# Softmax denominators carried to the output scaling by a small transpose and a DRAM broadcast, with a separate expert accumulator

A Trainium2 kernel in raw Bass, reviewed for correctness before it was run.

## The reference

~~~python
import numpy as np
import jax
import jax.numpy as jnp
def _softmax(x, axis=-1):
    return jax.nn.softmax(x, axis=axis)
def _gelu(x):
    return jax.nn.gelu(x, approximate=True)
def _silu(x):
    return jax.nn.silu(x)
def _sigmoid(x):
    return jax.nn.sigmoid(x)
def _layernorm(x, axis=-1, eps=1e-05):
    m = jnp.mean(x, axis=axis, keepdims=True)
    v = jnp.var(x, axis=axis, keepdims=True)
    return (x - m) / jnp.sqrt(v + eps)
def _scatter_add(tgt, idx, src, axis=0):
    return tgt.at[idx].add(src)
def _segment_sum(src, seg, n):
    return jax.ops.segment_sum(src, seg, n)
kernel_name = 'mk_prb_d1_jaxref_r8_336b27'
def setup_inputs(seed: int=0):
    np.random.seed(seed)
    _w = jnp.asarray
    def _L0_attn_setup():
        import jax, jax.numpy as jnp
        import numpy as np
        EPS = 1e-06
        def _rmsnorm(x, scale):
            var = jnp.mean(jnp.square(x), axis=-1, keepdims=True)
            return x * jax.lax.rsqrt(var + EPS) * scale
        key = jax.random.key(seed)
        ks = jax.random.split(key, 6)
        B, S, D, H, Dh = (2, 256, 128, 16, 64)
        x = jax.random.normal(ks[0], (B, S, D), dtype=jnp.float32)
        norm_scale = jnp.ones((D,), dtype=jnp.float32)
        wq = jax.random.normal(ks[1], (D, H, Dh), dtype=jnp.float32) / np.sqrt(D)
        wk = jax.random.normal(ks[2], (D, H, Dh), dtype=jnp.float32) / np.sqrt(D)
        wv = jax.random.normal(ks[3], (D, H, Dh), dtype=jnp.float32) / np.sqrt(D)
        w_out = jax.random.normal(ks[4], (H, Dh, D), dtype=jnp.float32) / np.sqrt(H * Dh)
        b_out = jnp.zeros((D,), dtype=jnp.float32)
        return {'x': x, 'norm_scale': norm_scale, 'wq': wq, 'wk': wk, 'wv': wv, 'w_out': w_out, 'b_out': b_out}
    _L0_attn_in = _L0_attn_setup()
    def _L0_ffn_setup():
        import jax, jax.numpy as jnp
        import numpy as np
        EMB, HID, E, TOPK = (128, 512, 8, 2)
        key = jax.random.key(seed)
        ks = jax.random.split(key, 10)
        s = 0.02
        return {'x': jax.random.normal(ks[0], (4, 256, EMB), jnp.float32), 'rw1': s * jax.random.normal(ks[1], (EMB, HID), jnp.float32), 'rb1': jnp.zeros((HID,), jnp.float32), 'rw2': s * jax.random.normal(ks[2], (HID, E), jnp.float32), 'rb2': jnp.zeros((E,), jnp.float32), 'w1': s * jax.random.normal(ks[3], (E, EMB, HID), jnp.float32), 'b1': jnp.zeros((E, HID), jnp.float32), 'w2': s * jax.random.normal(ks[4], (E, HID, EMB), jnp.float32), 'b2': jnp.zeros((E, EMB), jnp.float32)}
    _L0_ffn_in = _L0_ffn_setup()
    _d = {'L0_attn_x': _L0_attn_in['x'], 'L0_attn_norm_scale': _L0_attn_in['norm_scale'], 'L0_attn_wq': _L0_attn_in['wq'], 'L0_attn_wk': _L0_attn_in['wk'], 'L0_attn_wv': _L0_attn_in['wv'], 'L0_attn_w_out': _L0_attn_in['w_out'], 'L0_attn_b_out': _L0_attn_in['b_out'], 'L0_ffn_rw1': _L0_ffn_in['rw1'], 'L0_ffn_rb1': _L0_ffn_in['rb1'], 'L0_ffn_rw2': _L0_ffn_in['rw2'], 'L0_ffn_rb2': _L0_ffn_in['rb2'], 'L0_ffn_w1': _L0_ffn_in['w1'], 'L0_ffn_b1': _L0_ffn_in['b1'], 'L0_ffn_w2': _L0_ffn_in['w2'], 'L0_ffn_b2': _L0_ffn_in['b2']}
    _x0 = _d['L0_attn_x']
    _d['L0_attn_x'] = jax.random.normal(jax.random.fold_in(jax.random.key(seed), 1), (16, 512, 128), dtype=_x0.dtype)
    del _x0
    return _d
def reference(L0_attn_x, L0_attn_norm_scale, L0_attn_wq, L0_attn_wk, L0_attn_wv, L0_attn_w_out, L0_attn_b_out, L0_ffn_rw1, L0_ffn_rb1, L0_ffn_rw2, L0_ffn_rb2, L0_ffn_w1, L0_ffn_b1, L0_ffn_w2, L0_ffn_b2):
    def _L0_attn_ref(x, norm_scale, wq, wk, wv, w_out, b_out):
        import jax, jax.numpy as jnp
        import numpy as np
        EPS = 1e-06
        def _rmsnorm(x, scale):
            var = jnp.mean(jnp.square(x), axis=-1, keepdims=True)
            return x * jax.lax.rsqrt(var + EPS) * scale
        dtype = x.dtype
        softmax_dtype = jnp.float32
        h = _rmsnorm(x, norm_scale)
        q = jnp.einsum('bsd,dhe->bshe', h, wq)
        k = jnp.einsum('bsd,dhe->bshe', h, wk)
        v = jnp.einsum('bsd,dhe->bshe', h, wv)
        head_dim = q.shape[-1]
        scale = head_dim ** (-0.5)
        q = (q * scale).astype(softmax_dtype)
        kf = k.astype(softmax_dtype)
        weights = jnp.einsum('bqhd,bkhd->bhqk', q, kf)
        weights = jax.nn.softmax(weights, axis=-1).astype(dtype)
        new_vals = jnp.einsum('bhqk,bkhd->bqhd', weights, v).astype(dtype)
        out = jnp.einsum('bqhe,hed->bqd', new_vals, w_out) + b_out
        return out
    def _L0_ffn_ref(x, rw1, rb1, rw2, rb2, w1, b1, w2, b2):
        import jax, jax.numpy as jnp
        import numpy as np
        EMB, HID, E, TOPK = (128, 512, 8, 2)
        B, S, D = x.shape
        logits = jax.nn.silu(jnp.einsum('bsd,dh->bsh', x, rw1) + rb1)
        logits = jnp.einsum('bsh,he->bse', logits, rw2) + rb2
        k_logits, k_index = jax.lax.top_k(logits, TOPK)
        k_prob = jax.nn.softmax(k_logits, axis=-1)
        xf = x.reshape(B * S, D)
        k_index_f = k_index.reshape(B * S, TOPK)
        k_prob_f = k_prob.reshape(B * S, TOPK)
        out = jnp.zeros_like(xf)
        for e in range(E):
            we = jnp.sum(jnp.where(k_index_f == e, k_prob_f, 0.0), axis=-1)
            h = jax.nn.silu(xf @ w1[e] + b1[e]) @ w2[e] + b2[e]
            out = out + we[:, None] * h
        return out.reshape(B, S, D)
    x = L0_attn_x
    xn = _layernorm(x, axis=-1)
    x = x + _L0_attn_ref(xn, L0_attn_norm_scale, L0_attn_wq, L0_attn_wk, L0_attn_wv, L0_attn_w_out, L0_attn_b_out) + _L0_ffn_ref(xn, L0_ffn_rw1, L0_ffn_rb1, L0_ffn_rw2, L0_ffn_rb2, L0_ffn_w1, L0_ffn_b1, L0_ffn_w2, L0_ffn_b2)
    return x
_drawn_inputs = setup_inputs
def setup_inputs(seed=0):
    import zlib
    import numpy as np
    out = dict(_drawn_inputs(seed))
    spreads = {'L0_attn_norm_scale': (1.0, 0.2),
     'L0_attn_b_out': (0.0, 0.1),
     'L0_ffn_rb1': (0.0, 0.277),
     'L0_ffn_rb2': (0.0, 0.1),
     'L0_ffn_b1': (0.0, 0.46),
     'L0_ffn_b2': (0.0, 0.1)}
    factors = {}
    for name, (base, spread) in spreads.items():
        noise = np.random.default_rng([zlib.crc32(name.encode()), seed]).standard_normal(out[name].shape)
        drawn = base * np.exp(spread * noise) if base else spread * noise
        out[name] = jnp.asarray(drawn.astype(out[name].dtype))
    for name, factor in factors.items():
        out[name] = (out[name] * factor).astype(out[name].dtype)
    return out
~~~

## The kernel before

This version passed the check below.

~~~python
from contextlib import ExitStack
import numpy as np
import concourse.bass as bass
from concourse import mybir
F32 = mybir.dt.float32
F32R = mybir.dt.float32r
ALU = mybir.AluOpType
ACT = mybir.ActivationFunctionType
AX = mybir.AxisListType
P = 128
D = 128
S = 512
H = 16
DH = 64
HP = H // 2
QT = S // P
E = 8
HID = 512
NC = HID // P
SLOTS = H * QT
LAG = 6
NP = 8
NX = 2
BIG = 1.0e30
FILL = [1, 3, 4, 5, 7, 8, 10, 11]
LEAD = 3
VALUES = [5, 7, 9, 11]
WEIGH = [8, 10, 13, 16, 20, 24, 28]
class Queues:
    def __init__(self):
        self.items = {"pe": [], "dve": [], "act": [], "pool": [], "sp": []}
        self.count = {}
        self.value = {}
    def add(self, engine, make, needs=(), name=None, step=1, sem=None):
        key = None
        if name is not None:
            key = sem or (engine + "_" + name[0])
            self.count[key] = self.count.get(key, 0) + step
            self.value[name] = (key, self.count[key])
        self.items[engine].append((make, [self.value[n] for n in needs if n is not None], key, step))
    def emit(self, engine, eng, sems):
        seen = {}
        for make, needs, key, step in self.items[engine]:
            for sem, value in needs:
                if seen.get(sem, 0) < value:
                    eng.wait_ge(sems[sem], value)
                    seen[sem] = value
            ins = make(eng)
            if key is not None:
                ins.then_inc(sems[key], step)
def block_kernel(nc, x, wq, wk, wv, wout, ns, bout, rw1, rb1, rw2, rb2, w1, b1, w2, b2, ident, lower, pick, out):
    NB = x.shape[0] // S
    q = Queues()
    with ExitStack() as ctx:
        def sb(name, shape, dt=F32):
            return ctx.enter_context(nc.sbuf_tensor(name, shape, dt))
        xin = sb("xin", [P, NX, QT, D])
        idn = sb("idn", [P, P])
        low = sb("low", [P, E * E])
        WQ = [sb("WQhi", [P, H * DH], F32R), sb("WQlo", [P, H * DH], F32R)]
        WK = [sb("WKhi", [P, H * DH], F32R), sb("WKlo", [P, H * DH], F32R)]
        WV = [sb("WVhi", [P, H * DH], F32R), sb("WVlo", [P, H * DH], F32R)]
        R1 = [sb("R1hi", [P, HID], F32R), sb("R1lo", [P, HID], F32R)]
        W1 = [sb("W1hi", [P, E * HID], F32R), sb("W1lo", [P, E * HID], F32R)]
        W2 = sb("W2hi", [P, E * NC * D], F32R)
        W2L = sb("W2lo", [P, 2, NC * D], F32R)
        WO = sb("WO", [P, HP, D])
        R2 = sb("R2", [P, NC, 32])
        RB2 = sb("RB2", [P, 1])
        PICK = sb("PICK", [P, E])
        RB1 = sb("RB1", [P, NC])
        B1 = sb("B1", [P, E * NC])
        NS = sb("NS", [P, 1])
        BB = sb("BB", [E, D])
        BO = sb("BO", [P, 1])
        bn = sb("bn", [P, QT, 6])
        mv = sb("mv", [P, QT, 2])
        lnt = sb("lnt", [P, 4, QT])
        sqi = sb("sqi", [P, 2 * QT])
        sqo = sb("sqo", [P, 2 * QT])
        XT = [sb("XThi", [P, S], F32R), sb("XTlo", [P, S], F32R)]
        HT = [sb("HThi", [P, S], F32R), sb("HTlo", [P, S], F32R)]
        V = sb("V", [P, QT, H * DH])
        QS = sb("QS", [P, 4, S], F32R)
        KS = sb("KS", [P, 4, 2, S], F32R)
        PR = sb("PR", [P, NP, S])
        rows = PR[:, 0:2].rearrange("p k (t d) -> p k t d", t=QT)
        C1 = PR[:, 2, 0:QT * E * E].rearrange("p (t a b) -> p t a b", t=QT, a=E)
        C2 = PR[:, 2, QT * E * E:2 * QT * E * E].rearrange("p (t a b) -> p t a b", t=QT, a=E)
        LG4 = PR[:, 3, :]
        NM = sb("NM", [P, 8])
        junk = sb("junk", [1, 4])
        RS = sb("RS", [P, 2, QT, H])
        RI = sb("RI", [P, 2, QT, 2])
        RX = sb("RX", [P, QT, P])
        RB = sb("RB", [P, S])
        PT = sb("PT", [P, 4, QT, S])
        OT = sb("OT", [P, HP, S])
        HS = PT[:, 0:2].rearrange("p a b s -> p (a b) s")
        WEB = PT[:, 2:4].rearrange("p a b s -> p (a b) s")
        HH = [(QS[:, 2, :], QS[:, 3, :]), (KS[:, 2, 0, :], KS[:, 2, 1, :]), (KS[:, 3, 0, :], KS[:, 3, 1, :])]
        LG = sb("LG", [P, QT, E])
        gt = PR[:, 3, 0:8 * QT * E].rearrange("p (k t e) -> p k t e", k=8, t=QT)
        gm = sb("gm", [P, 2, QT])
        WE = sb("WE", [P, 2, QT, E])
        WET = RB[0:E, :]
        acc = RX
        whole = acc[:].rearrange("p t d -> p (t d)")
        w2_lo = nc.dram_tensor("w2_lo", (E, P, NC * D), F32, kind="Internal").ap()
        we_rows = nc.dram_tensor("we_rows", (E, S), F32, kind="Internal").ap()
        bank = [ctx.enter_context(nc.psum_tensor(f"bank{i}", [P, 512], F32)) for i in range(8)]
        SR, TR, GB, OB, MB = [0, 1, 2], [3, 4], 5, 6, 7
        XR = TR + [OB]
        freed = {}
        turn = {"S": 0, "T": 0, "X": 0}
        def ring(name, banks):
            b = banks[turn[name] % len(banks)]
            turn[name] += 1
            return b
        add = q.add
        xv = x.rearrange("(b t p) d -> b p t d", t=QT, p=P)
        ov = out.rearrange("(b t p) d -> b p t d", t=QT, p=P)
        def load(name, dst, src):
            add("sp", lambda e: e.dma_start(dst, src), name=("load", name), step=16, sem="load_" + name)
        def load_x(b):
            add("sp", lambda e: e.dma_start(xin[:, b % NX], xv[b]),
                needs=[("st", b - NX)] if b >= NX else [],
                name=("x", b), step=16, sem=f"x_{b % NX}")
        wq_s = PT[:, 0, 0:2].rearrange("p a b -> p (a b)")
        wk_s = PT[:, 1, 0:2].rearrange("p a b -> p (a b)")
        wv_s = PT[:, 2, 0:2].rearrange("p a b -> p (a b)")
        r1_s = PT[:, 3, 0]
        def stage(n):
            src = (w1 if n < E else w2)[:, n % E * 512:(n % E + 1) * 512]
            add("sp", lambda e: e.dma_start(OT[:, 4 + n % 4, :], src), needs=[split_name(n - 4)] if n >= 4 else [],
                name=("stage", n), step=16, sem=f"stage_{n % 4}")
        def split_name(n):
            return ("wlo", "w1" if n < E else "w2", n % E)
        load_x(0)
        load("id", idn[:], ident)
        load("ns", NS[:], ns)
        load("wq", wq_s, wq)
        load("wk", wk_s, wk)
        load("wv", wv_s, wv)
        load("r1", r1_s, rw1)
        for n in range(4):
            stage(n)
        if NB > 1:
            load_x(1)
        load("low", low[:], lower)
        load("r2", R2[:].rearrange("p a b -> p (a b)"), rw2)
        load("rb2", RB2[:], rb2)
        load("rb1", RB1[:], rb1)
        load("b1", B1[:], b1)
        load("wo", WO[:].rearrange("p a b -> p (a b)"), wout)
        load("b2", BB[0:E, :], b2)
        load("bo", BO[:], bout)
        load("pick", PICK[:], pick)
        def stats(b, part=None):
            if part is None:
                for k in range(8):
                    stats(b, k)
            elif part == 0:
                for t in range(QT):
                    add("dve", lambda e, t=t: e.bn_stats(bn[:, t, :], xin[:, b % NX, t, :]),
                        needs=[("x", b), ("ln", b - 1, "mv") if b else None], name=("ln", b, "bn"))
            elif part == 1:
                for t in range(QT):
                    add("dve", lambda e, t=t: e.bn_aggr(mv[:, t, :], bn[:, t, :]),
                        needs=[("ln", b, "bn"), ("rows", b - 1) if b else None], name=("ln", b, "mv"))
            elif part == 2:
                add("dve", lambda e: e.tensor_scalar(lnt[:, 0, :], mv[:, :, 1], 1e-5, None, ALU.add),
                    needs=[("ln", b, "mv")], name=("ln", b, "a"))
            elif part == 3:
                add("dve", lambda e: e.reciprocal(sqi[:, 0:QT], lnt[:, 0, :]),
                    needs=[("ln", b, "a"), ("sqrt", b - 1) if b else None], name=("ln", b, "ra"))
            elif part == 4:
                add("dve", lambda e: e.tensor_tensor(lnt[:, 1, :], mv[:, :, 1], sqi[:, 0:QT], ALU.mult),
                    needs=[("ln", b, "ra")], name=("ln", b, "ms"))
            elif part == 5:
                add("dve", lambda e: e.tensor_scalar(lnt[:, 2, :], lnt[:, 1, :], 1e-6, None, ALU.add),
                    needs=[("ln", b, "ms")], name=("ln", b, "mse"))
            elif part == 6:
                add("dve", lambda e: e.reciprocal(lnt[:, 3, :], lnt[:, 2, :]),
                    needs=[("ln", b, "mse")], name=("ln", b, "rm"))
            else:
                add("dve", lambda e: e.tensor_tensor(sqi[:, QT:2 * QT], lnt[:, 3, :], sqi[:, 0:QT], ALU.mult),
                    needs=[("ln", b, "rm")], name=("ln", b, "rr"))
        def roots(b):
            add("act", lambda e: e.activation(sqo[:], sqi[:], ACT.Sqrt),
                needs=[("ln", b, "rr"), ("rows", b - 1) if b else None], name=("sqrt", b))
        def make_rows(b, ks=(1, 0)):
            for k in ks:
                for t in range(QT):
                    add("dve", lambda e, k=k, t=t: e.tensor_scalar(
                        rows[:, k, t, :], xin[:, b % NX, t, :], mv[:, t, 0:1], sqo[:, k * QT + t:k * QT + t + 1],
                        ALU.subtract, ALU.mult),
                        needs=[("sqrt", b), ("T", b - 1, SLOTS - 1) if b else None],
                        name=("rows", b) if k == 0 else ("hrows", b))
        def turn_rows(b, k):
            bk = GB if k else MB
            for t in range(QT):
                add("pe", lambda e, t=t: e.transpose(bank[bk][:, t * P:(t + 1) * P], rows[:, k, t, :], idn[:]),
                    needs=[("hrows" if k else "rows", b), ("load", "id"), freed.get(bk)], name=("hT" if k else "xT", b))
            T = HT if k else XT
            name = "hTs" if k else "xTs"
            old = None
            if b:
                old = ("S", b - 1, SLOTS - 1) if k else ("w1", b - 1, E * NC - 1)
            if k:
                add("dve", lambda e: e.tensor_scalar(T[0][:], bank[bk][:], NS[:], None, ALU.mult),
                    needs=[("hT", b), old, ("load", "ns")], name=(name, b, 0))
                add("dve", lambda e: e.scalar_tensor_tensor(T[1][:], bank[bk][:], NS[:], T[0][:],
                                                            ALU.mult, ALU.subtract),
                    needs=[(name, b, 0)], name=(name, b, 1))
            else:
                add("dve", lambda e: e.tensor_copy(T[0][:], bank[bk][:]), needs=[("xT", b), old], name=(name, b, 0))
                add("dve", lambda e: e.tensor_tensor(T[1][:], bank[bk][:], T[0][:], ALU.subtract),
                    needs=[(name, b, 0)], name=(name, b, 1))
            freed[bk] = (name, b, 1)
        def three(e, ps, w, m):
            e.matmul(ps, w[1], m[0], start=True, stop=False)
            e.matmul(ps, w[0], m[1], start=False, stop=False)
            return e.matmul(ps, w[0], m[0], start=False, stop=True)
        def halves(T, *idx):
            return [t[idx] for t in T]
        def preload(b, func):
            add("act", lambda e: e.activation(junk[:, 1:2], junk[:, 0:1], func), needs=[("junk",)])
        def split_weights(name, src, T, n, scale=1.0, on="pool"):
            for c in range(n) if isinstance(n, int) else n:
                s = slice(c * 512, (c + 1) * 512)
                add("act", lambda e, s=s: e.mul(T[0][:, s], src[:, s], scale), needs=[("load", name)], name=("whi", name, c))
                if on == "dve":
                    add("dve", lambda e, s=s: e.scalar_tensor_tensor(
                        T[1][:, s], src[:, s], scale, T[0][:, s], ALU.mult, ALU.subtract),
                        needs=[("whi", name, c)], name=("wlo", name, c))
                    continue
                if scale != 1.0:
                    add("pool", lambda e, s=s: e.tensor_scalar(src[:, s], src[:, s], scale, None, ALU.mult),
                        needs=[("whi", name, c)], name=("wsc", name, c))
                add("pool", lambda e, s=s: e.tensor_tensor(T[1][:, s], src[:, s], T[0][:, s], ALU.subtract),
                    needs=[("whi", name, c), ("wsc", name, c) if scale != 1.0 else None], name=("wlo", name, c))
        def split_chunk(n):
            ex = n % E
            s = slice(ex * 512, (ex + 1) * 512)
            src = OT[:, 4 + n % 4, :]
            hi = (W1[0] if n < E else W2)[:, s]
            lo = W1[1][:, s] if n < E else W2L[:, ex % 2, :]
            add("act", lambda e: e.copy(hi, src), needs=[("stage", n)], name=("whi",) + split_name(n)[1:])
            add("pool", lambda e: e.tensor_tensor(lo, src, hi, ALU.subtract),
                needs=[("whi",) + split_name(n)[1:], ("w2st", ex - 2) if n >= E + 2 else None], name=split_name(n))
            if n >= E:
                add("sp", lambda e: e.dma_start(w2_lo[ex], W2L[:, ex % 2, :].bitcast(F32)),
                    needs=[split_name(n)], name=("w2st", ex), step=16, sem=f"w2st_{ex % 2}")
            if n + 4 < 2 * E:
                stage(n + 4)
        def load_low(m):
            if m < NB * E:
                add("sp", lambda e: e.dma_start(W2L[:, m % 2, :].bitcast(F32), w2_lo[m % E]),
                    needs=[("w2st", E - 2), ("w2st", E - 1), ("w2", (m - 2) // E, (m - 2) % E) if m >= 2 else None],
                    name=("w2lo", m), step=16, sem=f"w2lo_{m % 2}")
        add("dve", lambda e: e.memset(junk[:], 0.5), name=("junk",))
        preload(0, ACT.Sqrt)
        stats(0)
        roots(0)
        make_rows(0, (1,))
        split_weights("wk", wk_s, WK, [0], on="dve")
        split_weights("wq", wq_s, WQ, [0], DH ** -0.5, on="dve")
        turn_rows(0, 1)
        def values(b, ts=range(QT)):
            for t in ts:
                for f in range(2):
                    bk = ring("S", SR)
                    add("pe", lambda e, t=t, f=f, bk=bk: three(
                        e, bank[bk][:], halves(HT, slice(None), slice(t * P, (t + 1) * P)),
                        halves(WV, slice(None), slice(f * 512, (f + 1) * 512))),
                        needs=[("hTs", b, 1), ("wlo", "wv", f), freed.get(bk)], name=("V", b, t, f))
                    eng = "act" if f else "dve"
                    copy = (lambda e, o, i: e.copy(o, i)) if f else (lambda e, o, i: e.tensor_copy(o, i))
                    add(eng, lambda e, t=t, f=f, bk=bk, copy=copy: copy(e, V[:, t, f * 512:(f + 1) * 512], bank[bk][:]),
                        needs=[("V", b, t, f), ("PV", b - 1, HP - 1) if b else None], name=("Vs", f, b, t))
                    freed[bk] = ("Vs", f, b, t)
        def project_pair(b, p, key):
            W, name = (WK, "k") if key else (WQ, "q")
            pb = GB if key or p else MB
            add("pe", lambda e: three(e, bank[pb][:], halves(W, slice(None), slice(p * P, (p + 1) * P)),
                                      halves(HT, slice(None), slice(None))),
                needs=[("hTs", b, 1), ("wlo", "w" + name, p // 4), freed.get(pb)], name=(name, b, p))
            n = b * HP + p
            old = pair_free(n)
            for j in range(2):
                hi, lo, src, own, other, h = pair_tiles(p, key, j)
                add("act", lambda e, hi=hi, src=src: e.copy(hi, src), needs=[(name, b, p), *old], name=(name + "hi", b, p, j))
        def pair_free(n):
            old = [("S", (n - 2) // HP, (n - 2) % HP * 8 + 7)] if n >= 2 else []
            if n % HP == 1 and n > HP:
                old.append(("w2", n // HP - 1, E - 1))
            return old
        def pair_tiles(p, key, j):
            h = (2 * p + j) % 4
            own, other = slice(j * DH, (j + 1) * DH), slice((1 - j) * DH, (2 - j) * DH)
            hi = KS[own, h, 0, :] if key else QS[own, h, :]
            lo = KS[own, h, 1, :] if key else QS[other, h, :]
            return hi, lo, bank[GB if key or p else MB][own, :], own, other, h
        def low_pair(b, p, key):
            name = "k" if key else "q"
            n = b * HP + p
            old = pair_free(n)
            for j in range(2):
                hi, lo, src, own, other, h = pair_tiles(p, key, j)
                add("dve", lambda e, hi=hi, lo=lo, src=src: e.tensor_tensor(lo, src, hi, ALU.subtract),
                    needs=[(name + "hi", b, p, j), *old], name=(name + "lo", b, p, j))
                if key:
                    add("sp", lambda e, h=h, own=own, other=other: e.dma_start(
                        KS[other, h].bitcast(F32), KS[own, h].bitcast(F32)),
                        needs=[(name + "lo", b, p, j), *old], name=("kdup", b, p, j), step=16, sem=f"kdup_{h}")
            freed[GB if key or p else MB] = (name + "lo", b, p, 1)
        def scores(b, i):
            h, t = divmod(i, QT)
            n = b * SLOTS + i
            p, j = divmod(h, 2)
            bk = ring("S", SR)
            def make(e):
                e.matmul(bank[bk][:], QS[:, h % 4, t * P:(t + 1) * P], KS[:, h % 4, 1, :], start=True, stop=False)
                return e.matmul(bank[bk][:], QS[:, h % 4, t * P:(t + 1) * P], KS[:, h % 4, 0, :], start=False, stop=True)
            add("pe", make, needs=[("qlo", b, p, j), ("klo", b, p, j), ("kdup", b, p, j), freed.get(bk)], name=("S", b, i))
            add("dve", lambda e: e.tensor_reduce(NM[:, n % 8:n % 8 + 1], bank[bk][:], AX.X, ALU.max, negate=True),
                needs=[("S", b, i), ("exp", (n - 8) // SLOTS, (n - 8) % SLOTS) if n >= 8 else None],
                name=("max", b, i))
            freed[bk] = ("exp", b, i)
            return bk
        def probs(b, i, bk):
            h, t = divmod(i, QT)
            n = b * SLOTS + i
            need = [("max", b, i)]
            if n >= NP:
                need.append(("T", (n - NP) // SLOTS, (n - NP) % SLOTS))
            if b >= 2:
                need.append(("ri", b - 2, h // 2))
            if b and i == 2:
                need.append(("gate", b - 1, 5))
            if b and i == 3:
                need.append(("gate", b - 1, 16))
            if i < 2:
                need.append(("xT", b))
            add("act", lambda e: e.activation(PR[:, n % NP, :], bank[bk][:], ACT.Exp, bias=NM[:, n % 8:n % 8 + 1],
                                              accum_out=RS[:, b % 2, t, h:h + 1]),
                needs=need, name=("exp", b, i))
        def turn_probs(b, i):
            h, t = divmod(i, QT)
            n = b * SLOTS + i
            bk = ring("T", TR)
            def make(e):
                for j in range(QT):
                    m = e.transpose(bank[bk][:, j * P:(j + 1) * P], PR[:, n % NP, j * P:(j + 1) * P], idn[:])
                return m
            add("pe", make, needs=[("exp", b, i), freed.get(bk)], name=("T", b, i))
            old = []
            m = b * H + h - 4
            if m >= 0:
                old = [("PV", m // H, m % H // 2)]
            if b and h < 2:
                old = [lo_name(b - 1, E * NC - 1), lo_name(b - 1, E * NC - 2), ("lg", b - 1)]
            if b and h in (2, 3):
                old = [("acc", b - 1, E - 1)]
            if b == 0 and h < 4:
                old = [("wlo",) + (("wq", 1), ("wk", 1), ("wv", 1), ("r1", 0))[h]]
            dst = PT[:, h % 4, :, t * P:(t + 1) * P]
            src = bank[bk][:].rearrange("p (j q) -> p j q", j=QT)
            if i % 2:
                add("act", lambda e: e.copy(dst, src), needs=[("T", b, i), *old], name=("PTa", b, h, t))
                freed[bk] = ("PTa", b, h, t)
            else:
                add("dve", lambda e: e.tensor_copy(dst, src), needs=[("T", b, i), *old], name=("PTd", b, h, t))
                freed[bk] = ("PTd", b, h, t)
        def pv(b, p, k):
            def make(e):
                for j in range(2):
                    h = 2 * p + j
                    m = e.matmul(bank[OB][j * DH:(j + 1) * DH, :], V[:, k, h * DH:(h + 1) * DH], PT[:, h % 4, k, :],
                                 start=(k == 0), stop=(k == QT - 1))
                return m
            needs = []
            if k == 0:
                h = 2 * p + 1
                needs = [("PTd", b, h, 2), ("PTa", b, h, 3), ("Vs", 0, b, QT - 1), ("Vs", 1, b, QT - 1), freed.get(OB)]
            add("pe", make, needs=needs, name=("PV", b, p) if k == QT - 1 else None)
        def denominators(b, p):
            n = b * HP + p
            add("dve", lambda e: e.reciprocal(RI[:, n % 2], RS[:, b % 2, :, 2 * p:2 * p + 2]),
                needs=[("exp", b, 8 * p + 7), ("rx", (n - 2) // HP, (n - 2) % HP) if n >= 2 else None],
                name=("ri", b, p))
            add("pool", lambda e: e.tensor_copy(
                RX[:].rearrange("p t (h e) -> p (t h) e", h=2),
                RI[:, n % 2].rearrange("p t h -> p (t h)").unsqueeze(2).to_broadcast([P, 2 * QT, DH])),
                needs=[("ri", b, p), ("R", (n - 1) // HP, (n - 1) % HP) if n else None,
                       ("oT", b - 1) if b and p == 0 else None], name=("rx", b, p))
        def spread(b, p):
            n = b * HP + p
            def make(e):
                for t in range(QT):
                    m = e.transpose(bank[MB][:, t * P:(t + 1) * P], RX[:, t, :], idn[:])
                return m
            prev = [("OT", (n - 1) // HP, (n - 1) % HP)] if n else []
            if b and p == 0:
                prev.append(("b2", b - 1))
                prev.append(("wrow", b - 1))
            add("pe", make, needs=[("rx", b, p), freed.get(MB)], name=("R", b, p))
            add("act", lambda e: e.copy(RB[:], bank[MB][:]), needs=[("R", b, p), *prev], name=("RB", b, p))
            freed[MB] = ("RB", b, p)
        def heads_out(b, p):
            add("dve", lambda e: e.tensor_tensor(OT[:, p, :], bank[OB][:], RB[:], ALU.mult),
                needs=[("PV", b, p), ("RB", b, p), ("OP", b - 1) if b else None,
                       split_name(8 + p) if b == 0 and p >= 4 else None], name=("OT", b, p))
            freed[OB] = ("OT", b, p)
        def attention(b):
            for i in range(SLOTS + LAG + 10):
                if i < SLOTS:
                    if i % 8 == 0 and i // 8 + 1 < HP:
                        project_pair(b, i // 8 + 1, True)
                    if i % 8 == 1 and i // 8 + 1 < HP:
                        low_pair(b, i // 8 + 1, True)
                    if i % 8 == 6 and i // 8 + 1 < HP:
                        low_pair(b, i // 8 + 1, False)
                    if i % 8 == 5 and i // 8 + 1 < HP:
                        project_pair(b, i // 8 + 1, False)
                    bk = scores(b, i)
                if b and i in FILL:
                    project(b - 1, FILL.index(i))
                if b and i == 14:
                    finish(b - 1)
                if b == 0 and i in (2, 5, 8, 11):
                    values(b, (i // 3,))
                if 0 <= i - LAG < SLOTS:
                    turn_probs(b, i - LAG)
                if i < SLOTS:
                    probs(b, i, bk)
                j = i - LAG - 9
                if j >= 0 and j % 2 == 0:
                    p, k = divmod(j // 2, 4)
                    if p < HP:
                        pv(b, p, k)
                        if k == 0:
                            denominators(b, p)
                        if k == 2:
                            spread(b, p)
                        if k == 3:
                            heads_out(b, p)
                if 26 <= i < 26 + 4 * 8 and i % 4 == 2 and b + 1 < NB:
                    stats(b + 1, (i - 26) // 4)
                if i == SLOTS and b + 1 < NB:
                    roots(b + 1)
                if i == SLOTS + 3:
                    preload(b, ACT.Silu)
                if b == 0 and i >= 2 and (i - 2) % 3 == 0 and (i - 2) // 3 < 2 * E:
                    split_chunk((i - 2) // 3)
                if b == 0 and i in (50, 51):
                    load_low(i - 50)
                if 0 <= i - SLOTS - LAG < len(tail):
                    tail[i - SLOTS - LAG](b)
        hcount = [0]
        hfree = {}
        on_pool = lambda n: n < 8 or n % 4 == 1
        def lo_name(b, n):
            return ("hloP" if on_pool(n) else "hloD", b, n)
        def hidden(b, T, off, bias, k, name, wlo):
            bk = ring("S", SR)
            add("pe", lambda e: three(e, bank[bk][:], halves(T, slice(None), slice(off, off + P)),
                                      halves(XT, slice(None), slice(None))),
                needs=[("xTs", b, 1), wlo, freed.get(bk)], name=(name, b, k))
            s = hcount[0] % 8
            hcount[0] += 1
            add("act", lambda e: e.activation(HS[:, s, :], bank[bk][:], ACT.Silu, bias=bias),
                needs=[(name, b, k), ("load", "rb1"), ("load", "b1"), hfree.get(s), ("PV", b, HP - 2)],
                name=(name + "s", b, k))
            freed[bk] = (name + "s", b, k)
            return s
        def router(b):
            return [hidden(b, R1, c * P, RB1[:, c:c + 1], c, "r1", ("wlo", "r1", 0)) for c in range(NC)]
        def expert_in(b, n):
            if n < E * NC:
                state["h", n] = hidden(b, W1, n * P, B1[:, n:n + 1], n, "w1", ("wlo", "w1", n // NC))
        def expert_halves(b, n):
            if n >= E * NC:
                return
            s = state["h", n]
            m = b * E * NC + n
            hi, lo = HH[m % 3]
            old = ("w2c", (m - 3) // (E * NC), (m - 3) % (E * NC)) if n >= 3 else ("S", b, SLOTS - 1)
            add("act", lambda e: e.copy(hi, HS[:, s, :]), needs=[("w1s", b, n), old], name=("hhi", b, n))
            add("pool" if on_pool(n) else "dve", lambda e: e.tensor_tensor(lo, HS[:, s, :], hi, ALU.subtract),
                needs=[("hhi", b, n), old], name=lo_name(b, n))
            hfree[s] = lo_name(b, n)
        def logits(b, hs):
            def make(e):
                for c in range(NC):
                    m = e.matmul(bank[MB][32 * c:32 * c + 32, :], R2[:, c, :], HS[:, hs[c], :], start=True, stop=True,
                                 tile_position=(0, 32 * c))
                return m
            add("pe", make, needs=[("r1s", b, NC - 1), ("load", "r2"), freed.get(MB)], name=("lg", b))
            for s in hs:
                hfree[s] = ("lg", b)
            add("dve", lambda e: e.tensor_scalar(LG4, bank[MB][:], RB2[:], None, ALU.add),
                needs=[("lg", b), ("load", "rb2"), ("T", b, SLOTS - 1)], name=("lgs", b))
            freed[MB] = ("lgs", b)
        def turn_logits(b):
            def make(e):
                for t in range(QT):
                    m = e.matmul(bank[MB][:, t * E:(t + 1) * E], LG4[:, t * P:(t + 1) * P], PICK[:], start=True, stop=True)
                return m
            add("pe", make, needs=[("lgs", b), ("load", "pick"), freed.get(MB)], name=("lgT", b))
        def gates(b):
            last = [("lgT", b)]
            def step(k, make, *more):
                add("dve", make, needs=[*last, *more], name=("gate", b, k))
                last[0] = ("gate", b, k)
            every = [P, QT, E, E]
            l1 = LG[:].unsqueeze(2).to_broadcast(every)
            l2 = LG[:].unsqueeze(3).to_broadcast(every)
            lw = low[:].rearrange("p (a b) -> p a b", a=E).unsqueeze(1).to_broadcast(every)
            step(0, lambda e: e.tensor_copy(LG[:], bank[MB][:, 0:QT * E].rearrange("p (t e) -> p t e", t=QT)))
            freed[MB] = ("gate", b, 0)
            step(1, lambda e: e.tensor_tensor(C1, l1, l2, ALU.is_ge), ("T", b, SLOTS - 1))
            step(2, lambda e: e.tensor_tensor(C2, l1, l2, ALU.is_gt))
            step(3, lambda e: e.tensor_tensor(C1, C1, lw, ALU.mult), ("load", "low"))
            step(4, lambda e: e.tensor_tensor(C1, C1, C2, ALU.max))
            step(5, lambda e: e.tensor_reduce(gt[:, 0], C1, AX.X, ALU.add))
            step(6, lambda e: e.tensor_scalar(gt[:, 1], gt[:, 0], 2.0, None, ALU.is_lt))
            step(7, lambda e: e.tensor_scalar(gt[:, 2], gt[:, 1], -BIG, BIG, ALU.mult, ALU.add))
            step(8, lambda e: e.tensor_tensor(gt[:, 3], gt[:, 1], LG[:], ALU.mult))
            step(9, lambda e: e.tensor_tensor(gt[:, 3], gt[:, 3], gt[:, 2], ALU.add))
            step(10, lambda e: e.tensor_reduce(gm[:, 0], LG[:], AX.X, ALU.max))
            step(11, lambda e: e.tensor_reduce(gm[:, 1], gt[:, 3], AX.X, ALU.min))
            m0 = gm[:, 0].unsqueeze(2).to_broadcast([P, QT, E])
            m1 = gm[:, 1].unsqueeze(2).to_broadcast([P, QT, E])
            step(12, lambda e: e.tensor_tensor(gt[:, 4], LG[:], m1, ALU.subtract))
            step(13, lambda e: e.tensor_tensor(gt[:, 5], LG[:], m0, ALU.subtract))
            step(14, lambda e: e.tensor_tensor(gt[:, 6], gt[:, 4], gt[:, 5], ALU.add))
        def gates_end(b):
            add("act", lambda e: e.activation(gt[:, 7], gt[:, 6], ACT.Tanh, scale=0.5),
                needs=[("gate", b, 14)], name=("tanh", b))
            add("dve", lambda e: e.tensor_scalar(gt[:, 0], gt[:, 7], 0.5, 0.5, ALU.mult, ALU.add),
                needs=[("tanh", b)], name=("gate", b, 15))
            add("dve", lambda e: e.tensor_tensor(WE[:, b % 2], gt[:, 0], gt[:, 1], ALU.mult),
                needs=[("gate", b, 15)], name=("gate", b, 16))
        def turn_gates(b):
            def make(e):
                for t in range(QT):
                    m = e.transpose(bank[MB][0:E, t * P:(t + 1) * P], WE[:, b % 2, t, :], idn[:])
                return m
            add("pe", make, needs=[("gate", b, 16), freed.get(MB)], name=("gT", b))
            add("dve", lambda e: e.tensor_copy(WET, bank[MB][0:E, :]),
                needs=[("gT", b), ("OT", b, HP - 1)], name=("gTs", b))
            freed[MB] = ("gTs", b)
            add("sp", lambda e: e.dma_start(we_rows, WET),
                needs=[("gTs", b), *[("web", b - 1, ex) for ex in range(E) if b]], name=("wrow", b), step=16, sem="wrow")
            for ex in range(E):
                add("sp", lambda e, ex=ex: e.dma_start(WEB[:, ex, :], we_rows[ex:ex + 1, :].to_broadcast([P, S])),
                    needs=[("wrow", b), ("PV", b, HP - 1)], name=("web", b, ex), step=16, sem=f"web_{ex}")
        obk = {}
        def expert_out(b, n):
            ex, c = divmod(n, NC)
            m = b * E + ex
            if c == 0:
                obk[0] = ring("X", XR)
            bk = obk[0]
            hi, lo = HH[(b * E * NC + n) % 3]
            wh, wl = W2[:, n * D:(n + 1) * D], W2L[:, m % 2, c * D:(c + 1) * D]
            def make(e):
                e.matmul(bank[bk][:], wh, hi, start=(c == 0), stop=False)
                e.matmul(bank[bk][:], wl, hi, start=False, stop=False)
                return e.matmul(bank[bk][:], wh, lo, start=False, stop=(c == NC - 1))
            add("pe", make, needs=[lo_name(b, n), ("w2lo", m), ("whi", "w2", E - 1), freed.get(bk) if c == 0 else None],
                name=("w2c", b, n))
            if c < NC - 1:
                return
            obk[ex + 1] = bk
            q.value[("w2", b, ex)] = q.value[("w2c", b, n)]
            load_low(m + 2)
        def weigh(b, ex, bk):
            dst = whole if ex == 0 else WEB[:, ex, :]
            add("dve", lambda e: e.tensor_tensor(dst, bank[bk][:], WEB[:, ex, :], ALU.mult),
                needs=[("w2", b, ex), ("web", b, ex), ("R", b, HP - 1)], name=("wy", b, ex))
            freed[bk] = ("wy", b, ex)
            if ex:
                add("pool", lambda e: e.tensor_tensor(whole, whole, WEB[:, ex, :], ALU.add),
                    needs=[("wy", b, ex), ("wy", b, 0), ("acc", b, ex - 1) if ex > 1 else None], name=("acc", b, ex))
        def gate_bias(b):
            add("pe", lambda e: e.matmul(bank[OB][:], BB[:], WET, start=True, stop=False),
                needs=[("OT", b, HP - 1), ("gTs", b), ("load", "b2"), freed.get(OB)], name=("b2", b))
        def project(b, p):
            add("pe", lambda e: e.matmul(bank[OB][:], WO[:, p, :], OT[:, p, :], start=False, stop=(p == HP - 1)),
                needs=[("OT", b, HP - 1), ("load", "wo")], name=("OP", b))
            if p == HP - 1:
                add("dve", lambda e: e.scalar_tensor_tensor(whole, bank[OB][:], BO[:], whole, ALU.add, ALU.add),
                    needs=[("OP", b), ("acc", b, E - 1), ("load", "bo")], name=("part", b))
                freed[OB] = ("part", b)
        def finish(b):
            def make(e):
                for t in range(QT):
                    m = e.transpose(bank[MB][:, t * P:(t + 1) * P], acc[:, t, :], idn[:])
                return m
            add("pe", make, needs=[("part", b), freed.get(MB)], name=("oT", b))
            rows_ = xin[:, b % NX].rearrange("p t d -> p (t d)")
            add("dve", lambda e: e.tensor_tensor(rows_, bank[MB][:], rows_, ALU.add),
                needs=[("oT", b), ("x", b)], name=("sum", b))
            freed[MB] = ("sum", b)
            add("sp", lambda e: e.dma_start(ov[b], xin[:, b % NX]), needs=[("sum", b)], name=("st", b), step=16, sem="st")
            if b + NX < NB:
                load_x(b + NX)
        state = {}
        tail = [
            lambda b: state.__setitem__("r", router(b)),
            lambda b: [f(b, n) for n in range(LEAD) for f in (expert_in, expert_halves)],
            lambda b: make_rows(b + 1, (1,)) if b + 1 < NB else None,
            lambda b: logits(b, state["r"]),
        ]
        def feed_forward(b):
            more = b + 1 < NB
            for n in range(E * NC):
                ex, c = divmod(n, NC)
                expert_in(b, n + LEAD)
                if n == 0:
                    turn_logits(b)
                    gates(b)
                if n == E * NC - NC:
                    preload(b, ACT.Exp)
                    if more:
                        turn_rows(b + 1, 0)
                if n == 3:
                    gates_end(b)
                if n == 5:
                    turn_gates(b)
                expert_out(b, n)
                expert_halves(b, n + LEAD)
                if n in WEIGH:
                    ex = WEIGH.index(n)
                    weigh(b, ex, obk[ex + 1])
                if n == 5 and more:
                    make_rows(b + 1, (0,))
                if n == 3 and more:
                    turn_rows(b + 1, 1)
                if n in VALUES and more:
                    values(b + 1, (VALUES.index(n),))
                if n == 24 and more:
                    project_pair(b + 1, 0, True)
                    low_pair(b + 1, 0, True)
                if n == 26 and more:
                    project_pair(b + 1, 0, False)
                    low_pair(b + 1, 0, False)
            weigh(b, E - 1, obk[E])
            gate_bias(b)
        project_pair(0, 0, True)
        low_pair(0, 0, True)
        project_pair(0, 0, False)
        low_pair(0, 0, False)
        preload(0, ACT.Exp)
        make_rows(0, (0,))
        split_weights("wv", wv_s, WV, 2)
        split_weights("wk", wk_s, WK, [1])
        split_weights("wq", wq_s, WQ, [1], DH ** -0.5)
        split_weights("r1", r1_s, R1, 1)
        turn_rows(0, 0)
        for b in range(NB):
            attention(b)
            feed_forward(b)
        for p in range(HP):
            project(NB - 1, p)
        finish(NB - 1)
        sems = {k: ctx.enter_context(nc.semaphore("s_" + k)) for k in q.count}
        block = ctx.enter_context(nc.Block())
        @block.sync
        def _(eng):
            q.emit("sp", eng, sems)
            for k, v in q.count.items():
                if k in ("st", "wrow") or k.startswith("w2st"):
                    eng.wait_ge(sems[k], v)
        @block.tensor
        def _(eng):
            q.emit("pe", eng, sems)
        @block.vector
        def _(eng):
            q.emit("dve", eng, sems)
        @block.scalar
        def _(eng):
            q.emit("act", eng, sems)
        @block.gpsimd
        def _(eng):
            q.emit("pool", eng, sems)
def arrange(a):
    f = np.ascontiguousarray
    x = a["L0_attn_x"]
    return {
        "x": f(x.reshape(-1, D)),
        "wq": f(a["L0_attn_wq"].reshape(D, H * DH)),
        "wk": f(a["L0_attn_wk"].reshape(D, H * DH)),
        "wv": f(a["L0_attn_wv"].reshape(D, H * DH)),
        "wout": f(a["L0_attn_w_out"].reshape(HP, P, D).transpose(1, 0, 2).reshape(P, HP * D)),
        "ns": f(a["L0_attn_norm_scale"].reshape(D, 1)),
        "bout": f(a["L0_attn_b_out"].reshape(D, 1)),
        "rw1": f(a["L0_ffn_rw1"]),
        "rb1": f(a["L0_ffn_rb1"].reshape(NC, P).T),
        "rw2": f(np.pad(a["L0_ffn_rw2"].reshape(NC, P, E).transpose(1, 0, 2), ((0, 0), (0, 0), (0, 32 - E))).reshape(P, NC * 32)),
        "rb2": f(np.pad(a["L0_ffn_rb2"].reshape(E, 1), ((0, P - E), (0, 0)))),
        "w1": f(a["L0_ffn_w1"].transpose(1, 0, 2).reshape(D, E * HID)),
        "b1": f(a["L0_ffn_b1"].reshape(E * NC, P).T),
        "w2": f(a["L0_ffn_w2"].reshape(E, NC, P, D).transpose(2, 0, 1, 3).reshape(P, E * NC * D)),
        "b2": f(a["L0_ffn_b2"]),
        "ident": np.eye(P, dtype=np.float32),
        "lower": np.tile(np.tril(np.ones((E, E), np.float32), -1).reshape(1, E * E), (P, 1)),
        "pick": np.tile(np.eye(32, E, dtype=np.float32), (4, 1)),
    }
def kernel(**inputs):
    import concourse.bacc as _bacc
    from concourse.bass_utils import run_bass_kernel_spmd as _run
    shape = inputs["L0_attn_x"].shape
    arrays = arrange({k: np.asarray(v) for k, v in inputs.items()})
    nc = _bacc.Bacc("TRN2", target_bir_lowering=False, num_devices=1)
    args = [nc.dram_tensor(f"in_{n}", v.shape, F32, kind="ExternalInput").ap() for n, v in arrays.items()]
    args.append(nc.dram_tensor("out_0", (shape[0] * shape[1], D), F32, kind="ExternalOutput").ap())
    block_kernel(nc, *args)
    r = _run(nc, [{f"in_{n}": v for n, v in arrays.items()}], core_ids=[0])
    return np.asarray(r.results[0]["out_0"]).reshape(shape)
~~~

## The change

The change removes the wide Pool copy, the four PE transposes and the ACT copy that expanded each head pair's reciprocal row sums into `RB`. The eight reciprocal columns of a pair are now transposed once into eight rows, copied to `RT`, stored in a DRAM scratch `l_rows`, and read back by a broadcasting DMA that fills 64 partitions per head. `RS` and `RI` become head-major so that the rows come out in the order the broadcast needs. `acc` gets its own buffer now that `RX` is gone, and the steps are issued a few slots earlier to hide the DMA latency.

~~~diff
--- before.py
+++ after.py
@@ -89,11 +89,11 @@
         C2 = PR[:, 2, QT * E * E:2 * QT * E * E].rearrange("p (t a b) -> p t a b", t=QT, a=E)
         LG4 = PR[:, 3, :]
         NM = sb("NM", [P, 8])
         junk = sb("junk", [1, 4])
-        RS = sb("RS", [P, 2, QT, H])
-        RI = sb("RI", [P, 2, QT, 2])
-        RX = sb("RX", [P, QT, P])
+        RS = sb("RS", [P, 2, H, QT])
+        RI = sb("RI", [P, 2, 2, QT])
+        RT = sb("RT", [2 * QT, P])
         RB = sb("RB", [P, S])
         PT = sb("PT", [P, 4, QT, S])
         OT = sb("OT", [P, HP, S])
         HS = PT[:, 0:2].rearrange("p a b s -> p (a b) s")
@@ -103,11 +103,12 @@
         gt = PR[:, 3, 0:8 * QT * E].rearrange("p (k t e) -> p k t e", k=8, t=QT)
         gm = sb("gm", [P, 2, QT])
         WE = sb("WE", [P, 2, QT, E])
         WET = RB[0:E, :]
-        acc = RX
+        acc = sb("acc", [P, QT, D])
         whole = acc[:].rearrange("p t d -> p (t d)")
         w2_lo = nc.dram_tensor("w2_lo", (E, P, NC * D), F32, kind="Internal").ap()
+        l_rows = nc.dram_tensor("l_rows", (2 * QT, P), F32, kind="Internal").ap()
         we_rows = nc.dram_tensor("we_rows", (E, S), F32, kind="Internal").ap()
         bank = [ctx.enter_context(nc.psum_tensor(f"bank{i}", [P, 512], F32)) for i in range(8)]
         SR, TR, GB, OB, MB = [0, 1, 2], [3, 4], 5, 6, 7
         XR = TR + [OB]
@@ -343,9 +344,9 @@
                 need.append(("gate", b - 1, 16))
             if i < 2:
                 need.append(("xT", b))
             add("act", lambda e: e.activation(PR[:, n % NP, :], bank[bk][:], ACT.Exp, bias=NM[:, n % 8:n % 8 + 1],
-                                              accum_out=RS[:, b % 2, t, h:h + 1]),
+                                              accum_out=RS[:, b % 2, h, t:t + 1]),
                 needs=need, name=("exp", b, i))
         def turn_probs(b, i):
             h, t = divmod(i, QT)
             n = b * SLOTS + i
@@ -386,29 +387,30 @@
                 needs = [("PTd", b, h, 2), ("PTa", b, h, 3), ("Vs", 0, b, QT - 1), ("Vs", 1, b, QT - 1), freed.get(OB)]
             add("pe", make, needs=needs, name=("PV", b, p) if k == QT - 1 else None)
         def denominators(b, p):
             n = b * HP + p
-            add("dve", lambda e: e.reciprocal(RI[:, n % 2], RS[:, b % 2, :, 2 * p:2 * p + 2]),
-                needs=[("exp", b, 8 * p + 7), ("rx", (n - 2) // HP, (n - 2) % HP) if n >= 2 else None],
+            add("dve", lambda e: e.reciprocal(RI[:, n % 2], RS[:, b % 2, 2 * p:2 * p + 2, :]),
+                needs=[("exp", b, 8 * p + 7), ("R", (n - 2) // HP, (n - 2) % HP) if n >= 2 else None],
                 name=("ri", b, p))
-            add("pool", lambda e: e.tensor_copy(
-                RX[:].rearrange("p t (h e) -> p (t h) e", h=2),
-                RI[:, n % 2].rearrange("p t h -> p (t h)").unsqueeze(2).to_broadcast([P, 2 * QT, DH])),
-                needs=[("ri", b, p), ("R", (n - 1) // HP, (n - 1) % HP) if n else None,
-                       ("oT", b - 1) if b and p == 0 else None], name=("rx", b, p))
+        def turn_denominators(b, p):
+            n = b * HP + p
+            add("pe", lambda e: e.transpose(bank[MB][0:2 * QT, 0:P], RI[:, n % 2].rearrange("p h t -> p (h t)"), idn[:]),
+                needs=[("ri", b, p), freed.get(MB)], name=("R", b, p))
         def spread(b, p):
             n = b * HP + p
-            def make(e):
-                for t in range(QT):
-                    m = e.transpose(bank[MB][:, t * P:(t + 1) * P], RX[:, t, :], idn[:])
-                return m
+            add("dve", lambda e: e.tensor_copy(RT[:], bank[MB][0:2 * QT, 0:P]),
+                needs=[("R", b, p), ("rrow", (n - 1) // HP, (n - 1) % HP) if n else None], name=("rt", b, p))
+            freed[MB] = ("rt", b, p)
+            add("sp", lambda e: e.dma_start(l_rows, RT[:]),
+                needs=[("rt", b, p), ("RB", (n - 1) // HP, (n - 1) % HP) if n else None],
+                name=("rrow", b, p), step=16, sem="rrow")
             prev = [("OT", (n - 1) // HP, (n - 1) % HP)] if n else []
             if b and p == 0:
                 prev.append(("b2", b - 1))
                 prev.append(("wrow", b - 1))
-            add("pe", make, needs=[("rx", b, p), freed.get(MB)], name=("R", b, p))
-            add("act", lambda e: e.copy(RB[:], bank[MB][:]), needs=[("R", b, p), *prev], name=("RB", b, p))
-            freed[MB] = ("RB", b, p)
+            add("sp", lambda e: e.dma_start(RB[:], l_rows.rearrange("(h t) q -> h (t q)", h=2).unsqueeze(1)
+                                            .to_broadcast([2, DH, S])),
+                needs=[("rrow", b, p), *prev], name=("RB", b, p), step=16, sem="RB")
         def heads_out(b, p):
             add("dve", lambda e: e.tensor_tensor(OT[:, p, :], bank[OB][:], RB[:], ALU.mult),
                 needs=[("PV", b, p), ("RB", b, p), ("OP", b - 1) if b else None,
                        split_name(8 + p) if b == 0 and p >= 4 else None], name=("OT", b, p))
@@ -426,9 +428,9 @@
                         project_pair(b, i // 8 + 1, False)
                     bk = scores(b, i)
                 if b and i in FILL:
                     project(b - 1, FILL.index(i))
-                if b and i == 14:
+                if b and i == 13:
                     finish(b - 1)
                 if b == 0 and i in (2, 5, 8, 11):
                     values(b, (i // 3,))
                 if 0 <= i - LAG < SLOTS:
@@ -440,13 +442,15 @@
                     p, k = divmod(j // 2, 4)
                     if p < HP:
                         pv(b, p, k)
                         if k == 0:
-                            denominators(b, p)
-                        if k == 2:
                             spread(b, p)
                         if k == 3:
                             heads_out(b, p)
+                if j >= -4 and j % 8 == 4 and (j + 4) // 8 < HP:
+                    denominators(b, (j + 4) // 8)
+                if j >= -2 and j % 8 == 6 and (j + 2) // 8 < HP:
+                    turn_denominators(b, (j + 2) // 8)
                 if 26 <= i < 26 + 4 * 8 and i % 4 == 2 and b + 1 < NB:
                     stats(b + 1, (i - 26) // 4)
                 if i == SLOTS and b + 1 < NB:
                     roots(b + 1)
@@ -579,9 +583,9 @@
             load_low(m + 2)
         def weigh(b, ex, bk):
             dst = whole if ex == 0 else WEB[:, ex, :]
             add("dve", lambda e: e.tensor_tensor(dst, bank[bk][:], WEB[:, ex, :], ALU.mult),
-                needs=[("w2", b, ex), ("web", b, ex), ("R", b, HP - 1)], name=("wy", b, ex))
+                needs=[("w2", b, ex), ("web", b, ex), ("oT", b - 1) if b and ex == 0 else None], name=("wy", b, ex))
             freed[bk] = ("wy", b, ex)
             if ex:
                 add("pool", lambda e: e.tensor_tensor(whole, whole, WEB[:, ex, :], ALU.add),
                     needs=[("wy", b, ex), ("wy", b, 0), ("acc", b, ex - 1) if ex > 1 else None], name=("acc", b, ex))
@@ -672,9 +676,9 @@
         @block.sync
         def _(eng):
             q.emit("sp", eng, sems)
             for k, v in q.count.items():
-                if k in ("st", "wrow") or k.startswith("w2st"):
+                if k in ("st", "wrow", "rrow") or k.startswith("w2st"):
                     eng.wait_ge(sems[k], v)
         @block.tensor
         def _(eng):
             q.emit("pe", eng, sems)
~~~

## The check

The check is the build for the chip, then a run in the instruction-level simulator with its race detector on. The run must end, and the outputs must be finite and agree with the reference within bounds. The ways it can end:

A. it passes
B. a data race: two accesses to the same memory (SBUF, PSUM or DRAM) that nothing orders, a PSUM bank conflict among them
C. a semaphore race: a wait that different increments can meet, or an increment or clear that is not ordered with a wait and can change what the wait sees
D. deadlock or hang: instructions wait on each other for ever, whether the build finds the cycle, the simulator stops, or the run times out
E. NaN or inf turns up in an output or on the way
F. wrong values: finite, but they differ from the reference by more than the check allows
G. a read of memory that was never written or still holds another tile's data, or an access out of bounds
H. the build refuses the kernel: no space, an operand or instruction that the hardware rules do not allow, or a check of the builder such as low-precision accumulation
I. the chip stops the program with an error

## The review, before the run

**The broadcast DMA (least trusted).** The destination is `RB[:]`, shape [128, 512]. The source is `l_rows.rearrange("(h t) q -> h (t q)", h=2).unsqueeze(1).to_broadcast([2, DH, S])`, shape [2, 64, 512]. Both hold 65,536 elements in the same order, but every other DMA in the file has equal shapes on its two sides. If the builder demands equal shapes, it refuses this one. Leaving `RB[:]` two-dimensional is right for the hardware: the Trainium skill's DMA page says an SBUF side takes its partition from dim 0 only. The split-and-merge rearrange is legal, since t has stride 128 over 128 elements of q. The old `RX` view used the same kind.

**SBUF space.** Summing the tensors gives 212,172 bytes per partition before. `acc` replaces `RX` at 2,048 bytes and `RT` adds 512, for 212,684. The skill's SBUF page leaves about 208 KiB, or 212,992. Padding every tensor to 32 bytes gives 212,800, which still fits. Padding to 64 bytes would not (213,184).

**Layout.**
- The exp writes `RS[:, b % 2, h, t:t + 1]`, and `ri` reads `2 * p:2 * p + 2` as [P, 2, 4].
- The transpose gives row h*4+t, so `RB[h*64+e, t*128+q]` is the reciprocal for head 2p+h and query t*128+q. `OT[:, p]` holds exactly that head and query.
- The [128, 8] to [8, 128] transpose has the same form as `turn_gates`.

**Bank MB.**
- R(b,p) is issued at i=13+8p and `rt` at i=15+8p. `freed[MB]` is updated only at `rt`, so no other MB user may fall between them.
- `finish(b-1)`, moved to i=13, comes earlier in the same iteration, so R(b,0) waits for ("sum", b-1).
- Pair projections with p>0 use GB. The last `rt` is at i=71 and `logits` is at i=73, so it waits for `rt`.

**RI, RT, l_rows.**
- `ri` n waits for ("R", n-2), which matches two buffers.
- `rt` n waits for ("rrow", n-1), the DMA that read `RT`.
- `rrow` n waits for ("RB", n-1), the DMA that read `l_rows`; RB n waits for `rrow` n.

**RB.** RB n waits for OT(n-1). At p=0 it also waits for ("b2", b-1) and ("wrow", b-1), the two readers of `WET`. `gTs` waits for OT(b,7), which waited for RB(b,7).

**acc.** wy(b,0) overwrites `whole` and now waits for ("oT", b-1), its last reader. The Pool adds wait for wy(b,0), and `part` waits for acc(b,7). Dropping the R need is right because `acc` no longer aliases `RX`.

**Orders lost with the old steps.** ACT no longer waits for OT, b2 or wrow, and Pool no longer waits for `ri`. ACT's other writes carry their own needs: exp names T, `ri` and the gates; PTa names PV, lo, lg or acc; `Vs` names PV; silu names PV(b,6) and `hfree`. Pool's `hloP` and `acc` name theirs.

**Semaphores.** `rrow` and `RB` each have one DMA in flight at a time, so each multiple of 16 has one meaning. Both end at 16×8×16=2048. The tail waits for `rrow`, and DVE consumes the last `RB`.

**Deadlock.** `Queues.add` resolves each need when the item is added. Every wait therefore points to an earlier item in one global order that all queues follow. The extra blocking on SP costs time but cannot form a cycle. The early calls find their names: `denominators` is at i=11+8p, after exp(8p+7).

**Uninitialised reads.** `rt` reads exactly the [0:8, 0:128] that R wrote. `RT`, `RB` and `whole` are fully written before use.

**Numerics.** The reciprocals are the same fp32 values through one identity transpose, one DVE copy and two DMAs.

A 68%, B 5%, C 2%, D 1%, E 1%, F 4%, G 2%, H 16%, I 1%.

Forecast: A.

## The result

The version passed the check.

## An earlier try

An earlier version of this change gave wrong values:

~~~text
output 0 (16, 512, 128): relative error 1.865e+01 (under 2e-2 is asked for); farthest at (11, 343, 24): 447.87969970703125 for -1.5884331464767456
~~~

From that version to this one:

~~~diff
--- before.py
+++ after.py
@@ -391,6 +391,8 @@
             add("dve", lambda e: e.reciprocal(RI[:, n % 2], RS[:, b % 2, 2 * p:2 * p + 2, :]),
                 needs=[("exp", b, 8 * p + 7), ("R", (n - 2) // HP, (n - 2) % HP) if n >= 2 else None],
                 name=("ri", b, p))
+        def turn_denominators(b, p):
+            n = b * HP + p
             add("pe", lambda e: e.transpose(bank[MB][0:2 * QT, 0:P], RI[:, n % 2].rearrange("p h t -> p (h t)"), idn[:]),
                 needs=[("ri", b, p), freed.get(MB)], name=("R", b, p))
         def spread(b, p):
@@ -427,7 +429,7 @@
                     bk = scores(b, i)
                 if b and i in FILL:
                     project(b - 1, FILL.index(i))
-                if b and i == 14:
+                if b and i == 13:
                     finish(b - 1)
                 if b == 0 and i in (2, 5, 8, 11):
                     values(b, (i // 3,))
@@ -444,8 +446,10 @@
                             spread(b, p)
                         if k == 3:
                             heads_out(b, p)
+                if j >= -4 and j % 8 == 4 and (j + 4) // 8 < HP:
+                    denominators(b, (j + 4) // 8)
                 if j >= -2 and j % 8 == 6 and (j + 2) // 8 < HP:
-                    denominators(b, (j + 2) // 8)
+                    turn_denominators(b, (j + 2) // 8)
                 if 26 <= i < 26 + 4 * 8 and i % 4 == 2 and b + 1 < NB:
                     stats(b + 1, (i - 26) // 4)
                 if i == SLOTS and b + 1 < NB:
~~~

## Why

**Bank MB between R and `rt`: the place the earlier try decides.** In both versions `R` for pair p is queued at i = 13 + 8p, from `j % 8 == 6` with j = i − 15. Its reader `rt` is queued in `spread` at i = 15 + 8p. Only `spread` sets `freed[MB] = ("rt", b, p)`, so the bank carries no mark between those two points. Any other MB writer queued there would take a stale `freed.get(MB)`.

In the earlier version `finish(b - 1)` stood at `i == 14`, inside that gap for p = 0 and every b ≥ 1. PE ran `R`, then the four `oT` transposes into the same bank. DVE then ran `sum`, and after it `rt`.

`rt` waited for `("R", b, p)`, which was already met, and read `bank[MB][0:2 * QT, 0:P]`. By then that region held transposed `acc`: rows for queries 0 to 7 of block b − 1. Those numbers went through `RT`, `l_rows` and `RB` as reciprocals for heads 0 and 1.

Every pair of accesses was ordered: PE in program order, then `sum` after `oT`, then `rt` after `sum` on DVE. So there was no race to report, only a finite wrong factor. A true reciprocal here is about 1 or less, because the exponentials are taken after subtracting the row maximum. An output value in its place can scale a head up strongly. That fits `447.87969970703125 for -1.5884331464767456`, which lies in batch 11, one of the blocks with b ≥ 1.

In the passing version `if b and i == 13:` stands earlier in the loop body than `turn_denominators`. `finish` sets `freed[MB] = ("sum", b)` for its own block, so R(b, 0) now waits for that read. `rt` then reads R's rows. No other MB user falls in the gap for any pair:
- `project_pair` and `low_pair` use GB for p > 0.
- The last `rt` is at i = 71, and `logits` follows at i = 73.

Swapping the two calls inside iteration 13 would bring the fault back (not run).

**What the second run changes besides.** The diff also moves the reciprocal to i = 11 + 8p, ahead of its transpose. By the code this gives DVE more time and does not touch MB. The two edits were not run apart, so only the trace assigns the cure to the move of `finish`.

**DRAM round trip.** `rrow` writes `l_rows`, and the `RB` load has `needs=[("rrow", b, p), *prev]`. The next `rrow` waits for the previous `RB`, and the next `rt` waits for the previous `rrow`. Dropping the first wait would let the load read the previous pair's rows (not run).

**Row order.** `RI[:, n % 2].rearrange("p h t -> p (h t)")` gives row h·4 + t, and `"(h t) q -> h (t q)"` undoes it. Keeping the old t-major `RI` with this rearrange would mix heads and query tiles (not run).

**Reuse of `RB` and `acc`.** The load at p = 0 waits for `("b2", b - 1)` and `("wrow", b - 1)`, the readers of `WET`. `acc` no longer aliases `RX`, and `wy` for expert 0 waits for `("oT", b - 1)`.

**Build.** The DMA from [2, 64, 512] into [128, 512] and the extra SBUF were accepted. The margin left in SBUF is not shown.

## On a chip

A simulator pass leaves the speed of the `RB` load open. The Trainium skill's page "DMA: Bandwidth & Descriptors" sets the number of engines by the slowest dimension of each side, so a source whose outermost dimension is 2 would run on at most two engines, each pair also paying two dependent DMA latencies. Correct order there rests on waiting for the full increment of 16, which the code does for `rrow` and `RB`, with one DMA in flight on each of those two semaphores; no chip run is shown.

## The review in hindsight

The forecast was right, and the step that carried it is the Bank MB paragraph: "`freed[MB]` is updated only at `rt`, so no other MB user may fall between them." It then placed `finish(b-1)` at i=13 ahead of R(b,0) in the same iteration. That is exactly the point on which the earlier try failed.

One real flaw is the weighting. The review named the broadcast DMA as the place of least trust and gave H 16%, while F got 4%. The builder took the DMA, and the place where a one-slot slip breaks the kernel was the unmarked gap on MB. The review stated the rule for that gap but did not say what breaking it would look like: ordered accesses, so no race, and finite wrong reciprocals.

The SBUF sum was left hanging on an assumed padding. The build settles only that it fits.

## What to carry to other kernels

When a bank's producer and consumer are split into separately scheduled steps, and the "freed by" mark is set only at the consumer, list every other user of that bank queued between the two. An intruder there can be fully ordered by in-order engines and the waits it brings itself, and then the result is wrong values and not a race, as in the earlier try. If an intruder is found, move it out of the gap together with its own reader and that reader's mark, then check that whichever writer comes next waits for that mark, and check the order within a single loop iteration too.
